# A change to a kernel

A Trainium2 kernel in raw Bass. Each change is traced through the code before it is run; then its result is given, and at the end why.

## The inputs

The reference program's inputs, by name, type and shape:

~~~text
x: float32 [2, 2048, 512]
ctx_1024: float32 [2, 154, 512]
itok_BxS2_4_31999: int32 [2, 154]
ctxb_2048x64: float32 [2, 154, 64]
mask_BxS2_ik0: int32 [2, 154]
L0_xattn_A: float32 [64, 64]
L0_xattn_Bmat: float32 [512, 64]
L0_xattn_Cmat: float32 [64, 512]
L0_xattn_W_in: float32 [512, 512]
L0_xattn_b_in: float32 [512]
L0_xattn_W_qkv: float32 [1536, 512]
L0_xattn_b_qkv: float32 [1536]
L0_xattn_W_o: float32 [512, 512]
L0_xattn_b_o: float32 [512]
L0_xattn_W_prog: float32 [512, 64]
L0_xattn_b_prog: float32 [512]
L0_xattn_g1: float32 [512]
L0_xattn_beta1: float32 [512]
L0_xattn_g2: float32 [512]
L0_xattn_beta2: float32 [512]
L1_xattn_Wq: float32 [512, 1024]
L1_xattn_bq: float32 [1024]
L1_xattn_Wk: float32 [512, 1024]
L1_xattn_bk: float32 [1024]
L1_xattn_Wv: float32 [512, 1024]
L1_xattn_bv: float32 [1024]
L1_xattn_Wo: float32 [1024, 512]
L1_xattn_bo: float32 [512]
L1_xattn_gamma: float32 [512]
L1_xattn_beta: float32 [512]
~~~

## The kernel

This version passes the check below. Parts that the changes do not touch are left out, as marked.

~~~python
from collections import Counter
from contextlib import ExitStack
import concourse.bass as bass
from concourse import mybir
F32 = mybir.dt.float32
F32R = mybir.dt.float32r
I32 = mybir.dt.int32
ALU = mybir.AluOpType
ACT = mybir.ActivationFunctionType
AX_X = mybir.AxisListType.X
P = 128
D = 512
KC = D // P
BATCH, SEQ = 2, 2048
TOKENS = BATCH * SEQ
BLOCK = 512
TILES = BLOCK // P
NBLK = TOKENS // BLOCK
BLK_PER_BATCH = SEQ // BLOCK
SLOTS = 2 * TILES
KEYS = 154
MAIN = P
REM = KEYS - MAIN
GAP = 32
CW = 2 * MAIN + 2 * GAP
HD = 64
PAIRW = 2 * KEYS
SECOND = MAIN + GAP
PW = SECOND + KEYS
STATE = 64
EPS = 1e-5
SCALE = 1.0 / 8.0
MASKED = 3.0e38
NO_KEY = 2.0e38
CHUNK = 16
CHUNKS = SEQ // CHUNK
ROUNDS = 2
SETTLED = 2.0 ** -18
def load_row(row):
    return row.rearrange("(a n) -> a n", a=1).broadcast_to([P, row.shape[0]])
PREV, CUR, NEXT = -1, 0, 1
TURN, AHEAD, VALUES, FILL, DRAIN, REFILL, STORE = range(7)
def layer0_places():
    steps = TILES * KC
    put = [(g - 2, AHEAD, "S", g) for g in range(steps)] + [(g, TURN, "PT", g) for g in range(steps)]
    put += [(g + 1, VALUES, "PV", g) for g in range(steps)]
    for t in range(TILES):
        end = KC * (t + 1)
        put += [(end, DRAIN, "ON", t), (end + 1, REFILL, "OT", t), (end + 2, REFILL, "WO", t), (end + 3, DRAIN, "RD", t),
                (end + 7, FILL, "YT", t), (end + 8, FILL, "U", t), (end + 4, STORE, "ST", t)]
    for j, (load, norm, turn) in enumerate(((0, 0, 1), (0, 1, 3), (0, 3, 5), (4, 7, 9))):
        put += [(load - steps, STORE, "LD", j), (norm - steps, STORE, "LN", j), (turn - steps, FILL, "XT", j)]
    put += [(g, FILL, "Q", c) for c, g in enumerate((10 - steps, 12 - steps, 15 - steps, 0))]
    return steps, put
def layer1_places():
    pairs = 2 * KC
    steps = TILES * pairs
    put = [(g - 2, AHEAD, "S", g) for g in range(steps)] + [(g, TURN, "PT", g) for g in range(steps)]
    put += [(g + 1, VALUES, "PV", g) for g in range(steps)]
    for o in range(2 * TILES):
        end = KC * (o + 1)
        put += [(end, DRAIN, "ON", o), (end + 1, REFILL, "OT", o), (end + 2, REFILL, "WO", o)]
        if o % 2:
            put += [(end + 3, DRAIN, "RD", o // 2), (end + 6, STORE, "ST", o // 2)]
    for j, (load, add, turn) in enumerate(((0, 4, 5), (0, 6, 7), (0, 8, 9), (6, 11, 12))):
        put += [(load - steps, STORE, "LD", j), (add - steps, FILL, "SS", j), (turn - steps, FILL, "XT", j)]
    put += [(g, FILL, "Q", c) for c, g in enumerate((13 - steps, 16 - steps, 20 - steps, 24 - steps, 28 - steps, 0, 3, 4))]
    return steps, put
class Plan:
    def __init__(self, steps, put):
        self.steps, self.put = steps, sorted(put, key=lambda x: (x[0], x[1]))
    def start(self):
        return [(kind, NEXT, idx) for step, _, kind, idx in self.put if step < 0]
    def items(self, first=False, last=False):
        at = []
        for rel in (PREV, CUR, NEXT):
            if (rel == PREV and first) or (rel == NEXT and last):
                continue
            for step, phase, kind, idx in self.put:
                here = step + rel * self.steps
                if 0 <= here < self.steps:
                    at.append((here, phase, kind, rel, idx))
        return [(kind, rel, idx) for _, _, kind, rel, idx in sorted(at, key=lambda x: (x[0], x[1]))]
    def end(self):
        return [(kind, CUR, idx) for step, _, kind, idx in self.put if step >= self.steps]
ALSO = {"SS": ("T",), "XT": ("T", "split"), "OT": ("T", "split"), "YT": ("T", "split"),
        "Q": ("G",), "U": ("G", "cat_read"), "WO": ("cat_read",)}
def counted(items, par):
    n = Counter()
    for kind, rel, idx in items:
        n[kind] += 1
        n.update(ALSO.get(kind, ()))
        if kind in ("LD", "ST"):
            n[kind, TILES * ((par + rel) % 2) + idx] += 1
    return n
class Item:
    def __init__(self, kind, blk, par, idx, seen, per=None, trip=0):
        self.kind, self.blk, self.par, self.idx = kind, blk, par, idx
        self.seen, self.per, self.trip = Counter(seen), per or {}, trip
    def done(self, x):
        return self.seen[x] + (self.per[x] * self.trip if self.per.get(x) else 0)
    def side(self, x):
        assert self.per.get(x, 0) % 2 == 0
        return self.seen[x] % 2
    @property
    def batch(self):
        return self.blk // BLK_PER_BATCH
    @property
    def tile(self):
        return self.blk * TILES + self.idx
    @property
    def slot(self):
        return TILES * self.par + self.idx
def walk(eng, plan):
    base = Counter()
    def straight(some, n, par):
        for kind, rel, idx in some:
            yield Item(kind, n + rel, (par + rel) % 2, idx, base)
            base.update(counted([(kind, rel, idx)], par))
    yield from straight(plan.start(), -1, 1)
    yield from straight(plan.items(first=True), 0, 0)
    body = plan.items()
    trips = (NBLK - 2) // 2
    per = counted(body, 1) + counted(body, 0)
    with eng.Fori(0, trips, 1) as i:
        seen = Counter(base)
        for half in range(2):
            n, par = 2 * i + (1 + half), (1 + half) % 2
            for kind, rel, idx in body:
                yield Item(kind, n + rel, (par + rel) % 2, idx, seen, per, i)
                seen.update(counted([(kind, rel, idx)], par))
    for x in per:
        base[x] += per[x] * trips
    yield from straight(plan.items(last=True), NBLK - 1, (NBLK - 1) % 2)
    yield from straight(plan.end(), NBLK - 1, (NBLK - 1) % 2)
def after(eng, sem, value):
    if isinstance(value, int) and value <= 0:
        return
    eng.wait_ge(sem, value)
class Chain:
    def __init__(self, eng, sem):
        self.eng, self.sem, self.n = eng, sem, 0
    def then(self, ins):
        self.n += 1
        ins.then_inc(self.sem, 1)
        self.eng.wait_ge(self.sem, self.n)
def product(nc, out, stationary, moving, start, stop):
    (sh, sl), (mh, ml) = stationary, moving
    nc.tensor.matmul(out, sh, mh, start=start, stop=False)
    nc.tensor.matmul(out, sh, ml, start=False, stop=False)
    return nc.tensor.matmul(out, sl, mh, start=False, stop=stop)
def build(nc, a, y_dram):
    scratch = nc.dram_tensor("x1_dram", (TOKENS, D), F32, kind="Internal").ap()
    with ExitStack() as ctx:
        sb, sem = makers(nc, ctx)
        keep = dict(
# ... lines 157 to 160 left out
            bank=[ctx.enter_context(nc.psum_tensor(f"bank{i}", [P, 512], F32)) for i in range(8)],
# ... lines 162 to 186 left out
def makers(nc, ctx):
    sb = lambda name, shape, dt: ctx.enter_context(nc.sbuf_tensor(name, shape, dt))
    sem = lambda name: ctx.enter_context(nc.semaphore(name))
    return sb, sem
# ... lines 191 to 194 left out
        wq=[sb(f"wq{tag}_{x}", [P, KC, width], F32R) for x in ("high", "low")],
        wo=[sb(f"wo{tag}_{x}", [P, pairs, D], F32R) for x in ("high", "low")],
# ... lines 197 to 202 left out
def evacuate_keys(nc, bank, l, u, bias):
# ... lines 204 to 211 left out
    return last
def evacuate_values(nc, bank, l, group, col):
    if group < BATCH:
        return nc.scalar.activation(l["vm"][:, group, col:col + D], bank[:], ACT.Copy)
# ... lines 216 to 222 left out
def context_columns(group):
    return slice(group * MAIN, group * MAIN + (MAIN if group < BATCH else 2 * GAP))
# ... lines 225 to 229 left out
def split_weight(nc, dve, l_pair, src, done):
    high, low = l_pair
    nc.vector.tensor_copy(high, src).then_inc(done[0], 1)
    done[1] += 1
    dve.wait_ge(done[0], done[1])
    nc.vector.tensor_tensor(low, src, high.bitcast(F32), ALU.subtract).then_inc(done[0], 1)
    done[1] += 1
def prepare_layer0(nc, ctx, sem, a, keep, l0):
    sb, _ = makers(nc, ctx)
    bank, ident = keep["bank"], keep["ident"]
    NQKV = 3 * KC
# ... lines 241 to 251 left out
    stats, mv = sb("ctx_stats", [P, 3, 6], F32), sb("ctx_mv", [P, 3, 2], F32)
    half, rstd = sb("ctx_minus_half", [P, 3], F32), sb("ctx_rstd", [P, 3], F32)
# ... lines 254 to 266 left out
    biases, filled, drained, split = sem("p_biases"), sem("p_filled"), sem("p_drained"), sem("p_split")
# ... lines 268 to 275 left out
    SMALL = 16 * 14
    block = ctx.enter_context(nc.Block())
    @block.sync
    def _(sp):
        sp.wait_ge(padded, 1)
        for b in range(BATCH):
            sp.dma_start(cx[:, b, :], a["ctx"][b, 0:MAIN, :]).then_inc(ctx_in, 16)
            sp.dma_start(cx[GAP * b:GAP * b + REM, 2, :], a["ctx"][b, MAIN:KEYS, :]).then_inc(ctx_in, 16)
        sp.dma_start(g1[:], load_row(a["g1"])).then_inc(row_in, 16)
        sp.dma_start(b1[:], load_row(a["beta1"])).then_inc(row_in, 16)
        wqkv = a["W_qkv"].rearrange("(m r p) n -> m p r n", p=P, r=KC)
        for m in (1, 2, 0):
            sp.dma_start(nat[:, KC * m:KC * m + KC, :], wqkv[m]).then_inc(w_in[m], 16)
        sp.dma_start(nat[:, NQKV:, :], a["W_o"].rearrange("(r p) n -> p r n", p=P)).then_inc(w_in[3], 16)
    @block.scalar
    def _(act):
# ... lines 292 to 306 left out
        for n, (kind, i) in enumerate(jobs):
# ... lines 308 to 335 left out
            elif kind == "bo":
                last = nc.scalar.activation(vbo[:], x[:], ACT.Copy)
            last.then_inc(drained, 1)
    @block.gpsimd
    def _(pool):
        nc.gpsimd.memset(cx[0:2 * GAP, 2, :], 0.0).then_inc(padded, 1)
        nc.gpsimd.memset(bm[:], 0.0).then_inc(padded, 1)
        nc.gpsimd.memset(ppr[:], 0.0).then_inc(padded, 1)
        nc.gpsimd.memset(ident[:], 0.0).then_inc(pool_step, 1)
        nc.gpsimd.memset(half[:], -0.5).then_inc(pool_step, 1)
        pool.wait_ge(pool_step, 2)
        nc.gpsimd.affine_select(out=ident[:], in_=ident[:], compare_op=ALU.not_equal, fill=1.0, base=0,
                                pattern=[[-1, P]], channel_multiplier=1).then_inc(consts, 1)
        nc.gpsimd.memset(ones[:], 1.0).then_inc(consts, 1)
        nc.gpsimd.memset(l0["kbd"][:], 0.0).then_inc(zeroed, 1)
        nc.gpsimd.memset(l0["vr"][:], 0.0).then_inc(zeroed, 1)
        pool.wait_ge(ctx_stats, 1)
        nc.gpsimd.tensor_tensor(rstd[:], mv[:, :, 1], half[:], ALU.pow).then_inc(pool_step, 1)
        pool.wait_ge(pool_step, 3)
        for g in range(3):
            w = MAIN if g < BATCH else 2 * GAP
            nc.gpsimd.tensor_scalar(cxn[0:w, g, :], cx[0:w, g, :], mv[0:w, g, 0:1], rstd[0:w, g:g + 1],
                                    ALU.subtract, ALU.mult).then_inc(ctx_normed, 1)
        pool.wait_ge(ctx_normed, 3)
        nc.gpsimd.memset(keep["hu"][0:STATE, :, :], 0.0).then_inc(pool_step, 1)
        pool.wait_ge(pool_step, 4)
        nc.gpsimd.memset(keep["hu"][STATE:P, :, 0:1], 0.0)
    @block.vector
    def _(dve):
        step = Chain(dve, dve_step)
        step.then(nc.vector.memset(mv[:], 1.0))
        dve.wait_ge(ctx_in, 64)
        for g in range(3):
            w = MAIN if g < BATCH else 2 * GAP
            step.then(nc.vector.bn_stats(stats[0:w, g, :], cx[0:w, g, :]))
            step.then(nc.vector.bn_aggr(mv[0:w, g, :], stats[0:w, g, :]))
        nc.vector.tensor_scalar(mv[:, :, 1], mv[:, :, 1], EPS, None, ALU.add).then_inc(ctx_stats, 1)
        dve.wait_ge(row_in, 32)
        for r in rows_order:
            dve.wait_ge(w_in[r // KC], 16)
            step.then(nc.vector.tensor_tensor_reduce(out=product_out[:], in0=nat[:, r, :], in1=b1[:], scale=1.0,
                                                     scalar=0.0, op0=ALU.mult, op1=ALU.add,
                                                     accum_out=wb[:, r:r + 1]))
            nc.vector.tensor_tensor(nat[:, r, :], nat[:, r, :], g1[:], ALU.mult).then_inc(scaled, 1)
            if r == NQKV - 1:
                dve.wait_ge(small_in, SMALL)
                nc.vector.tensor_tensor(wbias[:, KC:], bqkv[:, KC:], wb[:, KC:], ALU.add).then_inc(biases, 1)
        step.then(nc.vector.tensor_tensor(wbias[:, 0:KC], bqkv[:, 0:KC], wb[:, 0:KC], ALU.add))
        nc.vector.tensor_scalar(l0["nbq"][:], wbias[:, 0:KC], -SCALE, None, ALU.mult)
        dve.wait_ge(consts, 2)
        dve.wait_ge(biases, 1)
        for k in range(KC):
            nc.vector.tensor_scalar(vb_wide[:, k, :], ones[:], wbias[:, 2 * KC + k:2 * KC + k + 1], None,
                                    ALU.mult).then_inc(vb_ready, 1)
        done = [split, 0]
        dve.wait_ge(drained, after_job["wT", KC - 1])
        split_weight(nc, dve, [w[:] for w in l0["wq"]], wt[:, 0], done)
        dve.wait_ge(drained, after_job["wT", NQKV + KC - 1])
        split_weight(nc, dve, [w[:] for w in l0["wo"]], wt[:, 3], done)
        dve.wait_ge(drained, after_job["mean", 0])
        for b in range(BATCH):
            nc.vector.tensor_scalar(mean_wide[:, b, :], ones[0:64, :], mean[:, b:b + 1], None,
                                    ALU.mult).then_inc(mean_ready, 1)
        dve.wait_ge(drained, after_job["wu", 0])
        for c in range(KC):
            ins = nc.vector.tensor_scalar(wug[:, c, :], wur[:, c, :], g2[:, c:c + 1], None, ALU.mult)
            step.then(ins)
        split_weight(nc, dve, [w[:] for w in l0["wu"]], wug[:], done)
        for b in range(BATCH):
            dve.wait_ge(drained, after_job["mod", b])
            nc.vector.tensor_tensor(l0["mod"][:, b, :], l0["mod"][:, b, :], bp[:], ALU.add)
        dve.wait_ge(drained, after_job["bo", 0])
        nc.vector.tensor_tensor(l0["bo"][:], l0["bo"][:], vbo[:], ALU.add)
    @block.tensor
    def _(pe):
        pe.wait_ge(consts, 2)
        for n, (kind, i) in enumerate(jobs):
# ... lines 413 to 424 left out
            elif kind == "keys":
                if i == 0:
                    pe.wait_ge(drained, after_job["wT", 2 * KC - 1])
                for k in range(KC):
                    last = nc.tensor.matmul(x[:, 0:CW], wt[:, 1, k, P * i:P * i + P], ct[:, k, :],
                                            start=(k == 0), stop=(k == KC - 1))
            elif kind == "values":
                if i == 0:
                    pe.wait_ge(drained, after_job["wT", NQKV - 1])
                cols = context_columns(i)
                for k in range(KC):
# ... lines 436 to 453 left out
            elif kind == "ubias":
                pe.wait_ge(drained, after_job["wu", 0])
                for k in range(KC):
                    nc.tensor.matmul(x[:, 0:1], bm[:, k, :], b_in[:, k:k + 1], start=(k == 0), stop=False)
# ... lines 458 to 466 left out
def scan_and_prepare_layer1(nc, ctx, sem, a, keep, l1):
    sb, _ = makers(nc, ctx)
    bank, ident, hu, aa = keep["bank"], keep["ident"], keep["hu"], keep["aa"]
    U = l1["pairs"]
    W = U * P
# ... lines 472 to 484 left out
    split, filled, drained, wide_ready = sem("s_split"), sem("s_filled"), sem("s_drained"), sem("s_wide_ready")
# ... lines 486 to 489 left out
    SMALL = 16 * (4 + 7)
    SCAN_STEPS = ROUNDS * CHUNK
    before = hu[:, :, 0:SEQ].rearrange("p b (c s) -> p b c s", s=CHUNK)
# ... lines 493 to 495 left out
    def _(sp):
        sp.dma_start(stq[:], a["Wq"].rearrange("(k p) n -> p k n", p=P)).then_inc(wq_in, 16)
        sp.dma_start(sto[:], a["Wo"].rearrange("(k p) n -> p k n", p=P)).then_inc(wo_in, 16)
        sp.wait_ge(padded, 1)
        for b in range(BATCH):
            sp.dma_start(cx[:, b, :], a["ctx"][b, 0:MAIN, :]).then_inc(small_in, 16)
            sp.dma_start(cx[GAP * b:GAP * b + REM, 2, :], a["ctx"][b, MAIN:KEYS, :]).then_inc(small_in, 16)
        sp.dma_start(stk[:], a["Wk"].rearrange("(k p) n -> p k n", p=P)).then_inc(wk_in, 16)
        for b in range(BATCH):
            sp.dma_start(mask_in[:, b, :], load_row(a["mask"][b])).then_inc(small_in, 16)
        sp.dma_start(bk[:], a["bk"].rearrange("(c p) -> p c", p=P), allow_slow_non_contiguous=True).then_inc(small_in, 16)
        sp.dma_start(bv[:], a["bv"].rearrange("(c p) -> p c", p=P), allow_slow_non_contiguous=True).then_inc(small_in, 16)
        sp.dma_start(l1["nbq"][:], a["bq"].rearrange("(c p) -> p c", p=P), allow_slow_non_contiguous=True).then_inc(small_in, 16)
        sp.dma_start(l1["bo"][:], load_row(a["bo"])).then_inc(small_in, 16)
        sp.dma_start(l1["gamma"][:], load_row(a["gamma"])).then_inc(small_in, 16)
        sp.wait_ge(split, 2)
        sp.dma_start(stq[:], a["Wv"].rearrange("(k p) n -> p k n", p=P)).then_inc(wv_in, 16)
        sp.dma_start(l1["beta"][:], load_row(a["beta"])).then_inc(wv_in, 16)
        sp.wait_ge(wv_in, 32)
    @block.gpsimd
    def _(pool):
        nc.gpsimd.memset(cx[0:2 * GAP, 2, :], 0.0).then_inc(padded, 1)
        nc.gpsimd.memset(ones[:], 1.0).then_inc(consts, 1)
        nc.gpsimd.memset(l1["kbd"][:], 0.0).then_inc(zeroed, 1)
        nc.gpsimd.memset(l1["vr"][:], 0.0).then_inc(zeroed, 1)
    @block.tensor
    def _(pe):
        def scan_step(t, s):
            for b in range(BATCH):
                pe.wait_ge(h_ready, BATCH * s + b + 1)
                nc.tensor.matmul(bank[b][0:STATE, 0:CHUNKS], aa[:], before[:, b, :, bass.ds(t, 1)],
                                 start=True, stop=True).then_inc(z_ready, 1)
        with pe.Fori(0, ROUNDS, 1) as r:
            with pe.Fori(0, CHUNK, 1) as t:
                scan_step(t, r * CHUNK + t)
        pe.wait_ge(consts, 1)
        pe.wait_ge(goods_ready, 1)
        nc.tensor.matmul(bank[2][0:1, 0:1], good[:], ones[0:STATE, 0:1], start=True, stop=True).then_inc(goods_summed, 1)
        pe.wait_ge(flag_ready, 1)
        unsettled = pe.value_load(flag[0:1, 0:1], min_val=0, max_val=1)
        with pe.If(unsettled > 0):
            with pe.Fori(0, CHUNKS - ROUNDS, 1) as r:
                with pe.Fori(0, CHUNK, 1) as t:
                    scan_step(t, r * CHUNK + t + SCAN_STEPS)
        for n, (kind, i) in enumerate(jobs):
            after(pe, drained, n - 7)
            x = bank[n % 8]
            if kind == "ctxT":
                pe.wait_ge(small_in, SMALL)
                last = context_transposes(nc, x, cx, i, ident)
            elif kind == "keys":
                if i == 0:
                    pe.wait_ge(wk_in, 16)
                    pe.wait_ge(drained, after_job["ctxT", 2])
                for k in range(KC):
                    last = nc.tensor.matmul(x[:, 0:CW], stk[:, k, P * i:P * i + P], ct[:, k, :],
                                            start=(k == 0), stop=(k == KC - 1))
            elif kind == "values":
                group, part = i
                if i == (0, 0):
                    pe.wait_ge(wv_in, 32)
                cols = context_columns(group)
                for k in range(KC):
                    last = nc.tensor.matmul(x[0:cols.stop - cols.start, :], ct[:, k, cols], stq[:, k, D * part:D * part + D],
                                            start=(k == 0), stop=(k == KC - 1))
            elif kind == "bo":
                for k in range(U):
                    pe.wait_ge(wide_ready, k + 1)
                    last = nc.tensor.matmul(x[:], bv_wide[:, k % 4, :], sto[:, k, :], start=(k == 0), stop=(k == U - 1))
                    if k < U - 1:
                        last.then_inc(wide_used, 1)
            last.then_inc(filled, 1)
    @block.scalar
    def _(act):
        def scan_step(t, s):
            for b in range(BATCH):
                act.wait_ge(z_ready, BATCH * s + b + 1)
                nc.scalar.activation(state[0:STATE, b, :, bass.ds(t, 1)], bank[b][0:STATE, 0:CHUNKS].unsqueeze(2),
                                     ACT.Silu).then_inc(h_ready, 1)
        act.sem_inc(h_ready, BATCH)
        for r in range(ROUNDS):
            with act.Fori(0, CHUNK - 1, 1) as t:
                scan_step(t, t + r * CHUNK)
            if r == ROUNDS - 1:
                act.wait_ge(ends_kept, 1)
            scan_step(CHUNK - 1, CHUNK - 1 + r * CHUNK)
        act.wait_ge(flag_ready, 1)
        unsettled = act.value_load(flag[0:1, 0:1], min_val=0, max_val=1)
        with act.If(unsettled > 0):
            with act.Fori(0, CHUNKS - ROUNDS, 1) as r:
                with act.Fori(0, CHUNK, 1) as t:
                    scan_step(t, r * CHUNK + t + SCAN_STEPS)
        for n, (kind, i) in enumerate(jobs):
            act.wait_ge(filled, n + 1)
            x = bank[n % 8]
            if kind == "ctxT":
                cols = context_columns(i)
                w = cols.stop - cols.start
                last = nc.scalar.activation(ct[:, :, cols], x[:, 0:KC * w].rearrange("p (k c) -> p k c", k=KC), ACT.Copy)
            elif kind == "keys":
                if i == 0:
                    act.wait_ge(small_in, SMALL)
                    act.wait_ge(zeroed, 2)
                last = evacuate_keys(nc, x, l1, i, bk[:, i:i + 1])
            elif kind == "values":
                last = evacuate_values(nc, x, l1, i[0], D * i[1])
            elif kind == "bo":
                last = nc.scalar.activation(vbo[:], x[:], ACT.Copy)
            last.then_inc(drained, 1)
    @block.vector
    def _(dve):
        step = Chain(dve, dve_step)
        done = [split, 0]
        dve.wait_ge(wq_in, 16)
        split_weight(nc, dve, [w[:] for w in l1["wq"]], stq[:], done)
        dve.wait_ge(h_ready, BATCH + BATCH * (ROUNDS - 1) * CHUNK)
        nc.vector.tensor_copy(ends[:], state[0:STATE, :, :, CHUNK - 1]).then_inc(ends_kept, 1)
        dve.wait_ge(wo_in, 16)
        split_weight(nc, dve, [w[:] for w in l1["wo"]], sto[:], done)
        dve.wait_ge(small_in, SMALL)
        step.then(nc.vector.tensor_scalar(l1["nbq"][:], l1["nbq"][:], -SCALE, None, ALU.mult))
        for h, (dst, src, n) in enumerate(((0, 0, KEYS), (REM, 0, MAIN), (0, MAIN, REM))):
            nc.vector.tensor_scalar(l1["mask"][:, :, min(h, 1), dst:dst + n], mask_in[:, :, src:src + n], 0, MASKED,
                                    ALU.is_equal, ALU.mult)
        dve.wait_ge(h_ready, BATCH + BATCH * SCAN_STEPS)
        dve.wait_ge(ends_kept, 1)
        now = state[0:STATE, :, :, CHUNK - 1]
        step.then(nc.vector.tensor_tensor(diff[:], now, ends[:], ALU.subtract))
        step.then(nc.vector.tensor_tensor(diff[:], diff[:], diff[:], ALU.mult))
        step.then(nc.vector.tensor_tensor(ends[:], now, now, ALU.mult))
        step.then(nc.vector.tensor_reduce(limit[:], ends[:].rearrange("p b c -> p (b c)"), AX_X, ALU.max))
        step.then(nc.vector.tensor_scalar(limit[:], limit[:], SETTLED * SETTLED, None, ALU.mult))
        step.then(nc.vector.tensor_scalar(diff[:], diff[:], limit[:], None, ALU.is_le))
        nc.vector.tensor_reduce(good[:], diff[:].rearrange("p b c -> p (b c)"), AX_X, ALU.add).then_inc(goods_ready, 1)
        dve.wait_ge(goods_summed, 1)
        nc.vector.tensor_scalar(flag[:], bank[2][0:1, 0:1], float(STATE * BATCH * CHUNKS) - 0.5, None,
                                ALU.is_lt).then_inc(flag_ready, 1)
        dve.wait_ge(consts, 1)
        for k in range(U):
            after(dve, wide_used, k - 3)
            nc.vector.tensor_scalar(bv_wide[:, k % 4, :], ones[:], bv[:, k:k + 1], None, ALU.mult).then_inc(wide_ready, 1)
        dve.wait_ge(drained, after_job["bo", 0])
        nc.vector.tensor_tensor(l1["bo"][:], l1["bo"][:], vbo[:], ALU.add)
def run_layer(nc, ctx, sem, layer, keep, l, src_dram, dst_dram):
    sb, _ = makers(nc, ctx)
    name = lambda x: f"{x}_l{layer}"
    U = l["pairs"]
    hu, cc, ident = keep["hu"], keep["cc"], keep["ident"]
    ring = sb(name("ring"), [P, SLOTS, D], F32)
    xt = [sb(name(f"xT_{x}"), [P, KC, BLOCK], F32R) for x in ("high", "low")]
    qt = [sb(name(f"qT{i}"), [P, U, BLOCK], F32) for i in range(2)]
    probs = sb(name("probs"), [P, 2, PW], F32)
    pt = sb(name("probsT"), [P, 2, 3 * P], F32)
    heads = sb(name("heads"), [P, D], F32)
    cat = [sb(name(f"catT_{x}"), [P, KC, P], F32R) for x in ("high", "low")]
    least = sb(name("least"), [P, 4, 2], F32)
    sums = sb(name("sums"), [P, 2, 2 * KC], F32)
    inv = sb(name("inv"), [P, 2 * KC], F32)
    half = sb(name("minus_half"), [P, 1], F32)
    rstd = sb(name("rstd"), [P, 2, 2], F32)
    stats, mv = sb(name("stats"), [P, 2, 6], F32), sb(name("mv"), [P, 2, 2], F32)
    if layer == 0:
        xn = sb(name("xn"), [P, 2, D], F32)
        yn = sb(name("yn"), [P, D], F32)
    else:
        hs = sb(name("scan_tile"), [P, 2, P], F32)
        mask = sb(name("mask_now"), [P, 2, KEYS], F32)
    S, PT, O, T, G, W = keep["bank"][0:2], keep["bank"][2], keep["bank"][3], keep["bank"][4:6], keep["bank"][6], keep["bank"][7]
    slot_in = [sem(name(f"slot_in{i}")) for i in range(SLOTS)]
    slot_out = [sem(name(f"slot_out{i}")) for i in range(SLOTS)]
    s = {x: sem(name(x)) for x in (
        "pads", "tile_step", "tile_stats", "tile_rstd", "tile_normed", "bias_added", "hs_ready",
        "SS_filled", "XT_filled", "OT_filled", "YT_filled", "T_high", "T_drained", "G_filled", "G_drained", "scores_ready", "least_ready",
        "probs_ready", "pt_filled", "pt_drained", "pv_done", "inverses", "heads_ready", "cat_used",
        "W_drained", "out_step", "out_stats", "out_rstd", "out_normed", "out_pool", "out_ready", "mask_ready",
        "passed_dve", "passed_pool")}
    plan = Plan(*(layer0_places() if layer == 0 else layer1_places()))
    rows = lambda it: bass.ds(it.tile * P, P)
    hu_flat = hu[:].rearrange("p b s -> p (b s)")
    hu_cols = lambda it: bass.ds(it.tile * P + it.batch + 1, P)
    kbd = l["kbd"][:].rearrange("p b u c -> p (b u c)")
    vm = l["vm"][:].rearrange("p b c -> p (b c)")
# ... lines 678 to 680 left out
    def _(sp):
        for it in walk(sp, plan):
            if it.kind == "LD":
                stored = it.done(("ST", it.slot))
                if not isinstance(stored, int) or stored:
                    sp.wait_ge(slot_out[it.slot], 16 * stored)
                sp.dma_start(ring[:, it.slot, :], src_dram[rows(it), :]).then_inc(slot_in[it.slot], 16)
            elif it.kind == "ST":
                sp.wait_ge(s["out_ready"], it.done("ST") + 1)
                sp.dma_start(dst_dram[rows(it), :], ring[:, it.slot, :]).then_inc(slot_out[it.slot], 16)
        for i in range(SLOTS):
            sp.wait_ge(slot_out[i], 16 * (NBLK // 2))
    @block.tensor
    def _(pe):
        def transposes(it, chunk):
            after(pe, s["T_drained"], it.done("T") - 1)
            for k in range(KC):
                last = nc.tensor.transpose(T[it.side("T")][:, P * k:P * k + P], chunk(k), ident[:])
            last.then_inc(s[it.kind + "_filled"], 1)
        for it in walk(pe, plan):
            if it.kind == "SS":
                pe.wait_ge(s["hs_ready"], it.done("SS") + 1)
                after(pe, s["T_drained"], it.done("T") - 1)
                nc.tensor.matmul(T[it.side("T")][:], hs[:, it.side("SS"), :], cc[:], start=True, stop=True).then_inc(
                    s["SS_filled"], 1)
            elif it.kind == "XT":
                if layer == 0:
                    pe.wait_ge(s["tile_normed"], it.done("XT") + 1)
                    transposes(it, lambda k: xn[:, it.idx % 2, P * k:P * k + P])
                else:
                    pe.wait_ge(s["T_drained"], it.done("T"))
                    transposes(it, lambda k: ring[:, it.slot, P * k:P * k + P])
            elif it.kind == "Q":
                after(pe, s["T_drained"], it.done("T"))
                after(pe, s["G_drained"], it.done("G"))
                for k in range(KC):
                    last = product(nc, G[:], [w[:, k, P * it.idx:P * it.idx + P] for w in l["wq"]],
                                   [x[:, k, :] for x in xt], start=(k == 0), stop=(k == KC - 1))
                last.then_inc(s["G_filled"], 1)
            elif it.kind == "S":
                t, u = divmod(it.idx, U)
                if it.idx < U:
                    pe.wait_ge(s["G_drained"], it.done("G"))
                after(pe, s["probs_ready"], it.done("S") - 1)
                nc.tensor.matmul(S[it.idx % 2][:, 0:PAIRW], qt[it.par][:, u, P * t:P * t + P],
                                 kbd[:, bass.ds(it.batch * (U * PAIRW) + u * PAIRW, PAIRW)],
                                 start=True, stop=True).then_inc(s["scores_ready"], 1)
            elif it.kind == "PT":
                pe.wait_ge(s["probs_ready"], it.done("PT") + 1)
                after(pe, s["pt_drained"], it.done("PT"))
                side = it.idx % 2
                for n, col in enumerate((0, SECOND + REM, MAIN)):
                    last = nc.tensor.transpose(PT[:, P * n:P * n + P], probs[:, side, col:col + P], ident[:])
                last.then_inc(s["pt_filled"], 1)
            elif it.kind == "PV":
                u, side = it.idx % U, it.idx % 2
                first, col = it.idx % KC == 0, P * (it.idx % KC)
                pe.wait_ge(s["pt_drained"], it.done("PV") + 1)
                if first:
                    after(pe, s["heads_ready"], it.done("ON"))
                nc.tensor.matmul(O[:, col:col + P], pt[:, side, 2 * P:3 * P],
                                 vr[:, bass.ds(it.batch * (U * P) + u * P, P)], start=first, stop=False)
                for h in range(2):
                    last = nc.tensor.matmul(O[:, col + HD * h:col + HD * h + HD], pt[:, side, P * h:P * h + P],
                                            vm[:, bass.ds(it.batch * (U * P) + u * P + HD * h, HD)],
                                            start=False, stop=(it.idx % KC == KC - 1 and h == 1))
                last.then_inc(s["pv_done"], 1)
            elif it.kind == "OT":
                pe.wait_ge(s["heads_ready"], it.done("ON"))
                transposes(it, lambda k: heads[:, P * k:P * k + P])
            elif it.kind == "WO":
                part = it.idx % 2 if layer else 0
                pe.wait_ge(s["T_drained"], it.done("T"))
                if part == 0:
                    tile = it.done("WO") if layer == 0 else it.blk * TILES + it.idx // 2
                    after(pe, s["W_drained"], tile)
                for k in range(KC):
                    last = product(nc, W[:], [x[:, k, :] for x in cat], [w[:, KC * part + k, :] for w in l["wo"]],
                                   start=(k == 0 and part == 0), stop=(k == KC - 1 and (part == 1 or layer == 0)))
                last.then_inc(s["cat_used"], 1)
            elif it.kind == "YT":
                pe.wait_ge(s["out_normed"], it.done("YT") + 1)
                transposes(it, lambda k: yn[:, P * k:P * k + P])
            elif it.kind == "U":
                pe.wait_ge(s["T_drained"], it.done("T"))
                after(pe, s["G_drained"], it.done("G"))
                for k in range(KC):
                    last = product(nc, G[:, 0:P], [w[:, k, :] for w in l["wu"]],
                                   [x[:, k, :] for x in cat], start=(k == 0), stop=(k == KC - 1))
                last.then_inc(s["cat_used"], 1)
    @block.scalar
    def _(act):
        bank_T = [t[:].rearrange("p (k c) -> p k c", k=KC) for t in T]
        act.wait_ge(s["pads"], 1)
        for it in walk(act, plan):
            if it.kind in ("XT", "OT", "YT"):
                act.wait_ge(s[it.kind + "_filled"], it.done(it.kind) + 1)
                if it.kind == "XT":
                    after(act, s["G_filled"], it.done("Q"))
                    dst = xt[0][:, :, P * it.idx:P * it.idx + P]
                else:
                    after(act, s["cat_used"], it.done("cat_read"))
                    dst = cat[0][:]
                nc.scalar.activation(dst, bank_T[it.side("T")], ACT.Copy).then_inc(s["T_high"], 1)
            elif it.kind == "Q":
                act.wait_ge(s["G_filled"], it.done("Q") + 1)
                nc.scalar.activation(qt[it.par][:, it.idx, :], G[:], ACT.Identity, scale=-SCALE,
                                     bias=l["nbq"][:, it.idx:it.idx + 1]).then_inc(s["G_drained"], 1)
            elif it.kind == "U":
                act.wait_ge(s["cat_used"], it.done("cat_read") + 1)
                nc.scalar.activation(hu_flat[STATE:P, hu_cols(it)], G[STATE:P, 0:P], ACT.Identity,
                                     bias=l["ubias"][STATE:P]).then_inc(s["G_drained"], 1)
            elif it.kind == "S":
                side, o = it.idx % 2, it.idx // KC
                act.wait_ge(s["least_ready"], it.done("S") + 1)
                after(act, s["pt_filled"], it.done("S") - 1)
                for h in range(2):
                    col = 2 * (it.idx % KC) + h
                    last = nc.scalar.activation(probs[:, side, SECOND * h:SECOND * h + KEYS], S[side][:, KEYS * h:KEYS * h + KEYS],
                                                ACT.Exp, scale=-1.0, bias=least[:, it.idx % 4, h:h + 1],
                                                accum_out=sums[:, o % 2, col:col + 1])
                last.then_inc(s["probs_ready"], 1)
    @block.vector
    def _(dve):
        bank_T = [t[:].rearrange("p (k c) -> p k c", k=KC) for t in T]
        def statistics(which, x, step, count, ready):
            nc.vector.bn_stats(stats[:, which, :], x).then_inc(step, 1)
            dve.wait_ge(step, 2 * count + 1)
            dve.sem_inc(s["passed_dve"], 1)
            nc.vector.bn_aggr(mv[:, which, :], stats[:, which, :]).then_inc(step, 1)
            dve.wait_ge(step, 2 * count + 2)
            nc.vector.tensor_scalar(mv[:, which, 0:1], mv[:, which, 0:1], -1.0, None, ALU.mult)
            nc.vector.tensor_scalar(mv[:, which, 1:2], mv[:, which, 1:2], EPS, None, ALU.add).then_inc(ready, 1)
        for it in walk(dve, plan):
            if it.kind == "LN":
                dve.wait_ge(slot_in[it.slot], 16 * it.done(("LD", it.slot)))
                after(dve, s["tile_normed"], it.done("LN"))
                statistics(0, ring[:, it.slot, :], s["tile_step"], it.done("LN"), s["tile_stats"])
            elif it.kind == "SS":
                dve.wait_ge(slot_in[it.slot], 16 * it.done(("LD", it.slot)))
                dve.wait_ge(s["SS_filled"], it.done("SS") + 1)
                nc.vector.tensor_tensor(ring[:, it.slot, :], T[it.side("T")][:], ring[:, it.slot, :], ALU.add).then_inc(s["T_drained"], 1)
            elif it.kind in ("XT", "OT", "YT"):
                dve.wait_ge(s["T_high"], it.done("split") + 1)
                high, low = ([x[:, :, P * it.idx:P * it.idx + P] for x in xt] if it.kind == "XT" else [x[:] for x in cat])
                nc.vector.tensor_tensor(low, bank_T[it.side("T")], high.bitcast(F32), ALU.subtract).then_inc(s["T_drained"], 1)
            elif it.kind == "S":
                if layer == 1 and it.idx == 0:
                    after(dve, s["least_ready"], it.done("S"))
                    nc.vector.tensor_copy(mask[:].rearrange("p h k -> p (h k)"), l["mask"][:].rearrange("p b h k -> p (b h k)")[
                        :, bass.ds(it.batch * PAIRW, PAIRW)]).then_inc(s["mask_ready"], 1)
                    dve.wait_ge(s["mask_ready"], it.blk + 1)
                dve.wait_ge(s["scores_ready"], it.done("S") + 1)
                after(dve, s["probs_ready"], it.done("S") - 3)
                dve.sem_inc(s["passed_dve"], 1)
                bank_S = S[it.idx % 2]
                if layer == 0:
                    nc.vector.tensor_reduce(least[:, it.idx % 4, :], bank_S[:, 0:PAIRW].rearrange("p (h k) -> p h k", h=2),
                                            AX_X, ALU.min).then_inc(s["least_ready"], 1)
                else:
                    for h in range(2):
                        cols = bank_S[:, KEYS * h:KEYS * h + KEYS]
                        last = nc.vector.tensor_tensor_reduce(out=cols, in0=cols, in1=mask[:, h, :], scale=1.0, scalar=NO_KEY,
                                                              op0=ALU.add, op1=ALU.min, accum_out=least[:, it.idx % 4, h:h + 1])
                    last.then_inc(s["least_ready"], 1)
            elif it.kind == "PT":
                dve.wait_ge(s["pt_filled"], it.done("PT") + 1)
                after(dve, s["pv_done"], it.done("PT") - 1)
                nc.vector.tensor_copy(pt[:, it.idx % 2, :], PT[:, 0:3 * P]).then_inc(s["pt_drained"], 1)
            elif it.kind == "ON":
                dve.wait_ge(s["pv_done"], KC * (it.done("ON") + 1))
                nc.vector.reciprocal(inv[:], sums[:, it.idx % 2, :]).then_inc(s["inverses"], 1)
                dve.wait_ge(s["inverses"], it.done("ON") + 1)
                nc.vector.tensor_tensor(heads[:].rearrange("p (h d) -> p h d", d=HD), O[:].rearrange("p (h d) -> p h d", d=HD),
                                        inv[:].unsqueeze(2).to_broadcast([P, 2 * KC, HD]), ALU.mult).then_inc(s["heads_ready"], 1)
            elif it.kind == "RD":
                tile, x = it.done("RD"), ring[:, it.slot, :]
                dve.wait_ge(s["cat_used"], it.done("cat_read"))
                dve.wait_ge(s["bias_added"], tile + 1)
                nc.vector.tensor_tensor(x, W[:], x, ALU.add).then_inc(s["W_drained"], 1)
                dve.wait_ge(s["W_drained"], tile + 1)
                after(dve, s["out_normed"], tile)
                statistics(1, x, s["out_step"], tile, s["out_stats"])
    @block.gpsimd
    def _(pool):
        nc.gpsimd.memset(probs[:], 0.0)
        nc.gpsimd.memset(half[:], -0.5).then_inc(s["pads"], 1)
        pool.wait_ge(s["pads"], 1)
        def normalised(which, out, x, step, count, done):
            nc.gpsimd.tensor_tensor(rstd[:, which, 0:1], mv[:, which, 1:2], half[:], ALU.pow).then_inc(step, 1)
            pool.wait_ge(step, 2 * count + 1)
            nc.gpsimd.tensor_tensor(rstd[:, which, 1:2], mv[:, which, 0:1], rstd[:, which, 0:1], ALU.mult).then_inc(step, 1)
            pool.wait_ge(step, 2 * count + 2)
            if layer == 0:
                after(pool, *((s["YT_filled"], it.done("RD")) if which else (s["XT_filled"], it.done("LN") - 1)))
            pool.sem_inc(s["passed_pool"], 1)
            nc.gpsimd.tensor_scalar(out, x, rstd[:, which, 0:1], rstd[:, which, 1:2], ALU.mult, ALU.add).then_inc(done, 1)
        for it in walk(pool, plan):
            if it.kind == "LN":
                x = ring[:, it.slot, :]
                pool.wait_ge(s["tile_stats"], it.done("LN") + 1)
                normalised(0, xn[:, it.idx % 2, :], x, s["tile_rstd"], it.done("LN"), s["tile_normed"])
                pool.wait_ge(s["tile_normed"], it.done("LN") + 1)
                nc.gpsimd.tensor_tensor(x, x, l["bo"][:], ALU.add).then_inc(s["bias_added"], 1)
            elif it.kind == "SS":
                after(pool, s["SS_filled"], it.done("SS") - 1)
                nc.gpsimd.tensor_copy(hs[:, it.side("SS"), :], hu_flat[:, hu_cols(it)]).then_inc(s["hs_ready"], 1)
            elif it.kind == "XT" and layer == 1:
                x = ring[:, it.slot, :]
                pool.wait_ge(s["XT_filled"], it.done("XT") + 1)
                nc.gpsimd.tensor_tensor(x, x, l["bo"][:], ALU.add).then_inc(s["bias_added"], 1)
            elif it.kind == "RD":
                tile, x = it.done("RD"), ring[:, it.slot, :]
                pool.wait_ge(s["out_stats"], tile + 1)
                normalised(1, yn[:] if layer == 0 else x, x, s["out_rstd"], tile, s["out_normed"])
                pool.wait_ge(s["out_normed"], tile + 1)
                if layer == 0:
                    pool.sem_inc(s["passed_pool"], 1)
                    nc.gpsimd.tensor_tensor(x, x, l["mod"][:].rearrange("p b n -> p (b n)")[:, bass.ds(it.batch * D, D)],
                                            ALU.add).then_inc(s["out_ready"], 1)
                else:
                    nc.gpsimd.tensor_tensor(x, x, l["gamma"][:], ALU.mult).then_inc(s["out_pool"], 1)
                    pool.wait_ge(s["out_pool"], tile + 1)
                    nc.gpsimd.tensor_tensor(x, x, l["beta"][:], ALU.add).then_inc(s["out_ready"], 1)
_INS = {
    "x": "x", "ctx": "ctx_1024", "pp": "ctxb_2048x64", "mask": "mask_BxS2_ik0",
# ... lines 907 to 913 left out
def kernel(**inputs):
# ... lines 915 to 920 left out
    for short, name in _INS.items():
# ... lines 922 to 925 left out
        args[short] = nc.dram_tensor(f"in_{short}_dram", x.shape, _mybir.dt.from_np(x.dtype), kind="ExternalInput").ap()
    y = nc.dram_tensor("y_dram", (TOKENS, D), _mybir.dt.float32, kind="ExternalOutput").ap()
# ... lines 928 to 931 left out
~~~

## The check

Each version is built for the chip and then run in the instruction-level simulator with its race detector on. The run must end, and the outputs must be finite and agree with the reference within bounds. A version can fail by a data race, a semaphore race, a deadlock, NaN or inf, wrong values, a read of memory that it has not written, or a refusal by the build. The simulator fills memory that was never written with NaN and refuses most reads of bytes that still belong to an earlier tile. The race detector takes semaphore waits and drains, with what follows from them, as order. Queue order serves between TensorE's matmuls and transposes, except in the row-tile case below; on another engine it does not order a compute instruction's write after an earlier compute instruction's read, whatever the distance. It also counts as data races, when nothing orders them, two engines on one PSUM bank and 32-partition quadrant, reads included; two matmuls from different row tiles of one tiling mode into one bank and quadrant; and two Pool instructions in which different Q7 cores both read or both write the same 16 partitions, the cores being counted from each operand's start partition. A wait on an engine's compute instruction covers its earlier compute instructions. Most reads of SBUF or PSUM bytes last written under another tensor's name are refused, padding included.

## Change 1, to the kernel above

~~~diff
--- before.py
+++ after.py
@@ -39,18 +39,20 @@
 def load_row(row):
     return row.rearrange("(a n) -> a n", a=1).broadcast_to([P, row.shape[0]])
 PREV, CUR, NEXT = -1, 0, 1
-TURN, AHEAD, VALUES, FILL, DRAIN, REFILL, STORE = range(7)
+TURN, AHEAD, VALUES, LOW_X, LOW_CAT, FILL, DRAIN, REFILL, STORE = range(9)
 def layer0_places():
     steps = TILES * KC
     put = [(g - 2, AHEAD, "S", g) for g in range(steps)] + [(g, TURN, "PT", g) for g in range(steps)]
     put += [(g + 1, VALUES, "PV", g) for g in range(steps)]
     for t in range(TILES):
         end = KC * (t + 1)
-        put += [(end, DRAIN, "ON", t), (end + 1, REFILL, "OT", t), (end + 2, REFILL, "WO", t), (end + 3, DRAIN, "RD", t),
-                (end + 7, FILL, "YT", t), (end + 8, FILL, "U", t), (end + 4, STORE, "ST", t)]
-    for j, (load, norm, turn) in enumerate(((0, 0, 1), (0, 1, 3), (0, 3, 5), (4, 7, 9))):
-        put += [(load - steps, STORE, "LD", j), (norm - steps, STORE, "LN", j), (turn - steps, FILL, "XT", j)]
-    put += [(g, FILL, "Q", c) for c, g in enumerate((10 - steps, 12 - steps, 15 - steps, 0))]
+        put += [(end, DRAIN, "ON", t), (end + 1, REFILL, "OT", t), (end + 2, LOW_CAT, "OL", t), (end + 3, FILL, "WO", t),
+                (end + 4, DRAIN, "RD", t), (end + 5, DRAIN, "RN", t), (end + 5, STORE, "ST", t),
+                (end + 7, REFILL, "YT", t), (end + 8, LOW_CAT, "YL", t), (end + 8, REFILL, "U", t)]
+    for j, (load, norm, turn) in enumerate(((0, 0, 1), (0, 1, 3), (1, 5, 6), (5, 8, 9))):
+        put += [(load - steps, STORE, "LD", j), (norm - steps, STORE, "LN", j)]
+        put += [(turn - steps, FILL, "XT", j), (turn + 1 - steps, LOW_X, "XL", j)]
+    put += [(g, FILL, "Q", c) for c, g in enumerate((10 - steps, 12 - steps, 14 - steps, 0))]
     return steps, put
 def layer1_places():
     pairs = 2 * KC
@@ -59,12 +61,13 @@
     put += [(g + 1, VALUES, "PV", g) for g in range(steps)]
     for o in range(2 * TILES):
         end = KC * (o + 1)
-        put += [(end, DRAIN, "ON", o), (end + 1, REFILL, "OT", o), (end + 2, REFILL, "WO", o)]
+        put += [(end, DRAIN, "ON", o), (end + 1, REFILL, "OT", o), (end + 2, LOW_CAT, "OL", o), (end + 3, FILL, "WO", o)]
         if o % 2:
-            put += [(end + 3, DRAIN, "RD", o // 2), (end + 6, STORE, "ST", o // 2)]
-    for j, (load, add, turn) in enumerate(((0, 4, 5), (0, 6, 7), (0, 8, 9), (6, 11, 12))):
-        put += [(load - steps, STORE, "LD", j), (add - steps, FILL, "SS", j), (turn - steps, FILL, "XT", j)]
-    put += [(g, FILL, "Q", c) for c, g in enumerate((13 - steps, 16 - steps, 20 - steps, 24 - steps, 28 - steps, 0, 3, 4))]
+            put += [(end + 4, DRAIN, "RD", o // 2), (end + 5, DRAIN, "RN", o // 2), (end + 7, STORE, "ST", o // 2)]
+    for j, (load, add, turn) in enumerate(((0, 4, 5), (0, 6, 7), (0, 8, 9), (7, 11, 12))):
+        put += [(load - steps, STORE, "LD", j), (add - steps, FILL, "SS", j)]
+        put += [(turn - steps, FILL, "XT", j), (turn + 1 - steps, LOW_X, "XL", j)]
+    put += [(g, FILL, "Q", c) for c, g in enumerate((13 - steps, 17 - steps, 21 - steps, 25 - steps, 29 - steps, 0, 2, 4))]
     return steps, put
 class Plan:
     def __init__(self, steps, put):
@@ -83,7 +86,8 @@
         return [(kind, rel, idx) for _, _, kind, rel, idx in sorted(at, key=lambda x: (x[0], x[1]))]
     def end(self):
         return [(kind, CUR, idx) for step, _, kind, idx in self.put if step >= self.steps]
-ALSO = {"SS": ("T",), "XT": ("T", "split"), "OT": ("T", "split"), "YT": ("T", "split"),
+ALSO = {"SS": ("T", "drained"), "XT": ("T",), "OT": ("T",), "YT": ("T",),
+        "XL": ("split", "drained"), "OL": ("split", "drained"), "YL": ("split", "drained"),
         "Q": ("G",), "U": ("G", "cat_read"), "WO": ("cat_read",)}
 def counted(items, par):
     n = Counter()
@@ -651,7 +655,7 @@
     least = sb(name("least"), [P, 4, 2], F32)
     sums = sb(name("sums"), [P, 2, 2 * KC], F32)
     inv = sb(name("inv"), [P, 2 * KC], F32)
-    half = sb(name("minus_half"), [P, 1], F32)
+    fix = sb(name("ln_constants"), [P, 2, 2], F32)
     rstd = sb(name("rstd"), [P, 2, 2], F32)
     stats, mv = sb(name("stats"), [P, 2, 6], F32), sb(name("mv"), [P, 2, 2], F32)
     if layer == 0:
@@ -708,10 +712,10 @@
                     pe.wait_ge(s["tile_normed"], it.done("XT") + 1)
                     transposes(it, lambda k: xn[:, it.idx % 2, P * k:P * k + P])
                 else:
-                    pe.wait_ge(s["T_drained"], it.done("T"))
+                    pe.wait_ge(s["T_drained"], it.done("drained"))
                     transposes(it, lambda k: ring[:, it.slot, P * k:P * k + P])
             elif it.kind == "Q":
-                after(pe, s["T_drained"], it.done("T"))
+                after(pe, s["T_drained"], it.done("drained"))
                 after(pe, s["G_drained"], it.done("G"))
                 for k in range(KC):
                     last = product(nc, G[:], [w[:, k, P * it.idx:P * it.idx + P] for w in l["wq"]],
@@ -750,7 +754,7 @@
                 transposes(it, lambda k: heads[:, P * k:P * k + P])
             elif it.kind == "WO":
                 part = it.idx % 2 if layer else 0
-                pe.wait_ge(s["T_drained"], it.done("T"))
+                pe.wait_ge(s["T_drained"], it.done("drained"))
                 if part == 0:
                     tile = it.done("WO") if layer == 0 else it.blk * TILES + it.idx // 2
                     after(pe, s["W_drained"], tile)
@@ -762,7 +766,7 @@
                 pe.wait_ge(s["out_normed"], it.done("YT") + 1)
                 transposes(it, lambda k: yn[:, P * k:P * k + P])
             elif it.kind == "U":
-                pe.wait_ge(s["T_drained"], it.done("T"))
+                pe.wait_ge(s["T_drained"], it.done("drained"))
                 after(pe, s["G_drained"], it.done("G"))
                 for k in range(KC):
                     last = product(nc, G[:, 0:P], [w[:, k, :] for w in l["wu"]],
@@ -771,7 +775,7 @@
     @block.scalar
     def _(act):
         bank_T = [t[:].rearrange("p (k c) -> p k c", k=KC) for t in T]
-        act.wait_ge(s["pads"], 1)
+        act.wait_ge(s["pads"], 4)
         for it in walk(act, plan):
             if it.kind in ("XT", "OT", "YT"):
                 act.wait_ge(s[it.kind + "_filled"], it.done(it.kind) + 1)
@@ -805,12 +809,9 @@
         bank_T = [t[:].rearrange("p (k c) -> p k c", k=KC) for t in T]
         def statistics(which, x, step, count, ready):
             nc.vector.bn_stats(stats[:, which, :], x).then_inc(step, 1)
-            dve.wait_ge(step, 2 * count + 1)
+            dve.wait_ge(step, count + 1)
             dve.sem_inc(s["passed_dve"], 1)
-            nc.vector.bn_aggr(mv[:, which, :], stats[:, which, :]).then_inc(step, 1)
-            dve.wait_ge(step, 2 * count + 2)
-            nc.vector.tensor_scalar(mv[:, which, 0:1], mv[:, which, 0:1], -1.0, None, ALU.mult)
-            nc.vector.tensor_scalar(mv[:, which, 1:2], mv[:, which, 1:2], EPS, None, ALU.add).then_inc(ready, 1)
+            nc.vector.bn_aggr(mv[:, which, :], stats[:, which, :]).then_inc(ready, 1)
         for it in walk(dve, plan):
             if it.kind == "LN":
                 dve.wait_ge(slot_in[it.slot], 16 * it.done(("LD", it.slot)))
@@ -820,10 +821,10 @@
                 dve.wait_ge(slot_in[it.slot], 16 * it.done(("LD", it.slot)))
                 dve.wait_ge(s["SS_filled"], it.done("SS") + 1)
                 nc.vector.tensor_tensor(ring[:, it.slot, :], T[it.side("T")][:], ring[:, it.slot, :], ALU.add).then_inc(s["T_drained"], 1)
-            elif it.kind in ("XT", "OT", "YT"):
+            elif it.kind in ("XL", "OL", "YL"):
                 dve.wait_ge(s["T_high"], it.done("split") + 1)
-                high, low = ([x[:, :, P * it.idx:P * it.idx + P] for x in xt] if it.kind == "XT" else [x[:] for x in cat])
-                nc.vector.tensor_tensor(low, bank_T[it.side("T")], high.bitcast(F32), ALU.subtract).then_inc(s["T_drained"], 1)
+                high, low = ([x[:, :, P * it.idx:P * it.idx + P] for x in xt] if it.kind == "XL" else [x[:] for x in cat])
+                nc.vector.tensor_tensor(low, bank_T[it.side("drained")], high.bitcast(F32), ALU.subtract).then_inc(s["T_drained"], 1)
             elif it.kind == "S":
                 if layer == 1 and it.idx == 0:
                     after(dve, s["least_ready"], it.done("S"))
@@ -858,23 +859,30 @@
                 dve.wait_ge(s["cat_used"], it.done("cat_read"))
                 dve.wait_ge(s["bias_added"], tile + 1)
                 nc.vector.tensor_tensor(x, W[:], x, ALU.add).then_inc(s["W_drained"], 1)
+            elif it.kind == "RN":
+                tile, x = it.done("RN"), ring[:, it.slot, :]
                 dve.wait_ge(s["W_drained"], tile + 1)
                 after(dve, s["out_normed"], tile)
                 statistics(1, x, s["out_step"], tile, s["out_stats"])
     @block.gpsimd
     def _(pool):
         nc.gpsimd.memset(probs[:], 0.0)
-        nc.gpsimd.memset(half[:], -0.5).then_inc(s["pads"], 1)
-        pool.wait_ge(s["pads"], 1)
+        for row, col, value in ((0, 0, 0.0), (0, 1, EPS), (1, 0, -1.0), (1, 1, -0.5)):
+            nc.gpsimd.memset(fix[:, row, col:col + 1], value).then_inc(s["pads"], 1)
+        pool.wait_ge(s["pads"], 4)
         def normalised(which, out, x, step, count, done):
-            nc.gpsimd.tensor_tensor(rstd[:, which, 0:1], mv[:, which, 1:2], half[:], ALU.pow).then_inc(step, 1)
-            pool.wait_ge(step, 2 * count + 1)
-            nc.gpsimd.tensor_tensor(rstd[:, which, 1:2], mv[:, which, 0:1], rstd[:, which, 0:1], ALU.mult).then_inc(step, 1)
-            pool.wait_ge(step, 2 * count + 2)
+            nc.gpsimd.tensor_tensor(rstd[:, which, :], mv[:, which, :], fix[:, 0, :], ALU.add).then_inc(step, 1)
+            pool.wait_ge(step, 4 * count + 1)
+            nc.gpsimd.tensor_tensor(rstd[:, which, 1:2], rstd[:, which, 1:2], fix[:, 1, 1:2], ALU.pow).then_inc(step, 1)
+            pool.wait_ge(step, 4 * count + 2)
+            nc.gpsimd.tensor_tensor(rstd[:, which, 0:1], rstd[:, which, 0:1], rstd[:, which, 1:2], ALU.mult).then_inc(step, 1)
+            pool.wait_ge(step, 4 * count + 3)
+            nc.gpsimd.tensor_tensor(rstd[:, which, 0:1], rstd[:, which, 0:1], fix[:, 1, 0:1], ALU.mult).then_inc(step, 1)
+            pool.wait_ge(step, 4 * count + 4)
             if layer == 0:
-                after(pool, *((s["YT_filled"], it.done("RD")) if which else (s["XT_filled"], it.done("LN") - 1)))
+                after(pool, *((s["YT_filled"], it.done("RN")) if which else (s["XT_filled"], it.done("LN") - 1)))
             pool.sem_inc(s["passed_pool"], 1)
-            nc.gpsimd.tensor_scalar(out, x, rstd[:, which, 0:1], rstd[:, which, 1:2], ALU.mult, ALU.add).then_inc(done, 1)
+            nc.gpsimd.tensor_scalar(out, x, rstd[:, which, 1:2], rstd[:, which, 0:1], ALU.mult, ALU.add).then_inc(done, 1)
         for it in walk(pool, plan):
             if it.kind == "LN":
                 x = ring[:, it.slot, :]
@@ -889,8 +897,8 @@
                 x = ring[:, it.slot, :]
                 pool.wait_ge(s["XT_filled"], it.done("XT") + 1)
                 nc.gpsimd.tensor_tensor(x, x, l["bo"][:], ALU.add).then_inc(s["bias_added"], 1)
-            elif it.kind == "RD":
-                tile, x = it.done("RD"), ring[:, it.slot, :]
+            elif it.kind == "RN":
+                tile, x = it.done("RN"), ring[:, it.slot, :]
                 pool.wait_ge(s["out_stats"], tile + 1)
                 normalised(1, yn[:] if layer == 0 else x, x, s["out_rstd"], tile, s["out_normed"])
                 pool.wait_ge(s["out_normed"], tile + 1)
~~~

### Trace

1. Hunks in order.
 - Phases gain `LOW_X` and `LOW_CAT`, both ahead of `FILL`.
 - `layer0_places`: new items XL, OL, YL, RN; WO, RD, ST, YT, U, LD, LN, XT and Q move.
 - `layer1_places`: XL, OL, RN are new; WO, RD, ST, LD and Q move.
 - `ALSO`: "T" counts fills, and the new "drained" counts drains.
 - `half` becomes `fix` [P,2,2].
 - PE waits on `T_drained` for XT (layer 1), Q, WO and U use `done("drained")`.
 - ACT waits `pads` >= 4.
 - `statistics` drops two scalar ops and one wait.
 - The DVE low split moves to XL/OL/YL and takes `side("drained")`.
 - RD is cut into RD and RN.
 - Pool: four memsets, four ops on `rstd` in `normalised`, and RN in place of RD.

2. Does drain order equal fill order on the two T banks? Layer 0, steps mod 16.
 - Fills: 1 XT0, OT3; 3 XT1, YT2; 5 OT0; 6 XT2; 7 YT3; 9 XT3, OT1; 11 YT0; 13 OT2; 15 YT1.
 - Drains: 2 XL0, OL3; 4 XL1, YL2; 6 OL0; 7 XL2; 8 YL3; 10 XL3, OL1; 12 YL0; 14 OL2; 0 YL1.
 - At step 6, OL0 (LOW_CAT) precedes the XT2 fill (FILL). At step 7, XL2 (LOW_X) precedes YT3 (REFILL).
 The two sequences are identical, so the drain with index n has the parity of fill n.

3. Same for layer 1, mod 32.
 - Fills: SS4, XT5, OT5, SS6, XT7, SS8, XT9, OT9, SS11, XT12, OT13, then OT17, 21, 25, 29 and 1.
 - Drains: SS4; 6 XL, OL, then SS6 in FILL; 8 XL, SS8; 10 XL, OL; SS11; 13 XL; 14 OL; then each OT one step later.
 The order matches again. The SS add still reads `T[it.side("T")]`; at every SS item all earlier fills are drained, so T and drained agree. Per block T is 12 in layer 0 and 16 in layer 1; the body holds two blocks, so the evenness assertion in `side` holds.

4. Can `after(pe, s["T_drained"], it.done("T") - 1)` overwrite a live bank or deadlock? Fill n needs n-1 drains, so fill n-2 has been read by DVE, and that split waited on `T_high`, so ACT has read it too. In program order at most one undrained fill stands before any new fill: OT at step 5 of layer 1 has only XT5 pending, and SS6 follows XL and OL. No fill waits for a later item.

5. Operands read through `done("drained")`. Layer 0 Q0 at 10 FILL follows XL3 at 10 LOW_X. Layer 1 Q0 at 13 FILL follows XL3 at 13 LOW_X. WO at end+3 follows OL at end+2. U at end+8 REFILL follows YL at end+8 LOW_CAT. Layer 1 XT at 5, 7, 9, 12 follows SS at 4, 6, 8, 11, whose ring add increments `T_drained`. All required drains are inside the count.

6. Might a delayed low split overwrite halves a product still reads? XL relies on the wait ACT made at XT, `after(act, s["G_filled"], it.done("Q"))`. A Q between XT and XL would break that. Layer 0 pairs 1/2, 3/4, 6/7, 9/10 against Q at 10, 12, 14, 0: none lies between. Layer 1 pairs 5/6 to 12/13 against 13, 17, 21, 25, 29, 0, 2, 4: none. For `cat` in layer 0 the order is WO3 at 3, YT2 at 3, U2 at 4, OT0 at 5, WO0 at 7, YT3 at 7, U3 at 8, OT1 at 9; each reader precedes the next writer, and no reader stands between a fill and its low split. The wrap (WO2, YT1 at 15; U1 at 0; OT3 at 1) has that form too. Layer 1 has OT end+1, OL end+2, WO end+3, OT end+5. Closed by the `cat_used` wait feeding `T_high`.

7. Query timing. Layer 0 Q3 at 0 comes before S3 at 1; layer 1 Q5, Q6, Q7 at 0, 2, 4 come before S5, S6, S7 at 3, 4, 5. `G_drained >= done("G")` covers them. U1 at step 0 REFILL comes after Q3 at FILL and waits for its drain. XT0 of the following block is at 1 or 5, after the last Q.

8. W bank. RD at end+4 waits `cat_used >= done("cat_read")`, which includes WO at end+3. At step 4 of layer 0, U2 is REFILL and RD3 is DRAIN, so RD does not count U2 and PE has no reversed order. The next WO, at end+7, waits `W_drained`. In layer 1 the part-0 WO waits on the tile number `blk * TILES + idx // 2`, met by preceding RDs.

9. Ring slots. Layer 0: ST at end+5 is 9, 13, 1, 5 (mod 16); LD j=2 is at 1 and j=3 at 5, both STORE, the same phase. Which comes first? `items` appends PREV before NEXT and the sort is stable, so ST is first and `done(("ST", slot))` includes it. Layer 1: ST3 at 39 becomes 7 and LD3 is at 7, with the same result. LN3 at 8 and SS3 at 11 follow their loads with the `slot_in` wait. LD0 precedes LN0 in `put`.

10. RN. It waits `W_drained >= tile + 1`, so `bn_stats` sees the summed ring. ST at end+5 STORE follows RN at end+5 DRAIN in layer 0. The `yn` reuse wait `YT_filled >= done("RN")`: RN of t+1 is at end+9, YT of t at end+7, so it is reachable and sufficient. For `xn`, LN at 0, 1, 5, 8 and XT at 1, 3, 6, 9: LN2 needs XT0, LN3 needs XT1, both earlier.

11. Removed DVE work. The step semaphore now gets one increment per call and the wait is `count + 1`. Does the dropped wait expose `stats` or `mv`? Next writes follow `tile_normed >= count` or `out_normed >= count`. Those increments come after Pool waited for `bn_aggr` and after its only `mv` read, so both buffers are free.

12. Pool arithmetic. rstd = (mean+0, var+EPS); col 1 to the power -0.5; col 0 times col 1; col 0 times -1. Output is x*rstd[1] + rstd[0], the same value as before. Four increments per call, with waits 4*count+1 to +4: call 0 uses 1..4, call 1 uses 5..8. The next call's first write follows the wait on the preceding `tensor_scalar`. All operands are fp32 SBUF from partition 0, so the Q7 cores match. `fix` is wholly written before `pads` >= 4, and the `probs` memset stands before those increments. Growth is 12 bytes per partition.

13. Start and end. `start()` emits the negative items in order, XL after XT; `end()` emits OL, WO, RD, RN, YT, YL, U sorted. First and last bodies drop PREV and NEXT, so no fill is left without its drain.

14. Weighing: no fault was found. The riskiest access is `bank_T[it.side("drained")]`, closed by the matched orders in steps 2 and 3; next is the ST/LD tie, closed by the stable sort. The forecast is a pass.

Verdict before the run: it passes the check (chance of passing: 91 in 100).

### Result

The version passed the check.

## Why change 1 passed

A near version failed with a data race:

~~~text
RaceCondition: Single-core race (core 0)
READ(catT_high_l0) without proper synchronization with prior op WRITE(catT_high_l0) which is Activation instruction #92, but this READ is only synchronized with Activation instructions through #91.
Prior Instruction I-2878 : ACT Activation wait:S[OT_filled_l0]>=1 out=[dt.float32r@catT_high_l0_set:[[512, 128], [1, 512]]] in=[dt.float32@bank5_set:[[512, 128], [1, 512]], 0, 1, 0] func=ActivationFunctionType.Copy  update:S[T_high_l0]++1
[cut]
~~~

From that version to this one:

~~~diff
--- before.py
+++ after.py
@@ -40,5 +40,5 @@
     return row.rearrange("(a n) -> a n", a=1).broadcast_to([P, row.shape[0]])
 PREV, CUR, NEXT = -1, 0, 1
-TURN, AHEAD, VALUES, FILL, DRAIN, REFILL, STORE = range(7)
+TURN, AHEAD, VALUES, LOW_X, LOW_CAT, FILL, DRAIN, REFILL, STORE = range(9)
 def layer0_places():
     steps = TILES * KC
@@ -47,10 +47,10 @@
     for t in range(TILES):
         end = KC * (t + 1)
-        put += [(end, DRAIN, "ON", t), (end + 1, REFILL, "OT", t), (end + 2, VALUES, "OL", t), (end + 3, FILL, "WO", t),
+        put += [(end, DRAIN, "ON", t), (end + 1, REFILL, "OT", t), (end + 2, LOW_CAT, "OL", t), (end + 3, FILL, "WO", t),
                 (end + 4, DRAIN, "RD", t), (end + 5, DRAIN, "RN", t), (end + 5, STORE, "ST", t),
-                (end + 7, REFILL, "YT", t), (end + 8, VALUES, "YL", t), (end + 8, REFILL, "U", t)]
-    for j, (load, norm, turn) in enumerate(((0, 0, 1), (0, 1, 3), (0, 3, 5), (4, 7, 9))):
+                (end + 7, REFILL, "YT", t), (end + 8, LOW_CAT, "YL", t), (end + 8, REFILL, "U", t)]
+    for j, (load, norm, turn) in enumerate(((0, 0, 1), (0, 1, 3), (1, 5, 6), (5, 8, 9))):
         put += [(load - steps, STORE, "LD", j), (norm - steps, STORE, "LN", j)]
-        put += [(turn - steps, FILL, "XT", j), (turn + 1 - steps, VALUES, "XL", j)]
+        put += [(turn - steps, FILL, "XT", j), (turn + 1 - steps, LOW_X, "XL", j)]
     put += [(g, FILL, "Q", c) for c, g in enumerate((10 - steps, 12 - steps, 14 - steps, 0))]
     return steps, put
@@ -62,10 +62,10 @@
     for o in range(2 * TILES):
         end = KC * (o + 1)
-        put += [(end, DRAIN, "ON", o), (end + 1, REFILL, "OT", o), (end + 2, VALUES, "OL", o), (end + 3, FILL, "WO", o)]
+        put += [(end, DRAIN, "ON", o), (end + 1, REFILL, "OT", o), (end + 2, LOW_CAT, "OL", o), (end + 3, FILL, "WO", o)]
         if o % 2:
             put += [(end + 4, DRAIN, "RD", o // 2), (end + 5, DRAIN, "RN", o // 2), (end + 7, STORE, "ST", o // 2)]
     for j, (load, add, turn) in enumerate(((0, 4, 5), (0, 6, 7), (0, 8, 9), (7, 11, 12))):
         put += [(load - steps, STORE, "LD", j), (add - steps, FILL, "SS", j)]
-        put += [(turn - steps, FILL, "XT", j), (turn + 1 - steps, VALUES, "XL", j)]
+        put += [(turn - steps, FILL, "XT", j), (turn + 1 - steps, LOW_X, "XL", j)]
     put += [(g, FILL, "Q", c) for c, g in enumerate((13 - steps, 17 - steps, 21 - steps, 25 - steps, 29 - steps, 0, 2, 4))]
     return steps, put
~~~

The easiest thing to break was the order in which DVE drains the two T banks. `T_high` is one counter, and a split waits on it with `it.done("split") + 1`, so split n is tied to copy n. The drain order must therefore equal the fill order, a requirement that comes from the code.

XT (FILL) and OT (REFILL) share a step. Their splits share the next one, where XL is NEXT and OL is CUR. In the near version both had phase VALUES, so the stable sort over `for rel in (PREV, CUR, NEXT)` put OL first. In layer 0's first body, four start XTs plus XT0, XT1 and XT2 make seven fills, so OT0 is the eighth, on bank5. OL0 came after six splits and waited for `T_high` >= 7, which is XT2's copy, then read `cat[0]`. That fits the message: `OT_filled_l0` >= 1, bank5, a read covered only through #91 when the write is #92. The reader is likely the OL0 subtract, since the message does not print it.

Now `LOW_X` sorts before `LOW_CAT`. At step 10 XL3 precedes OL1, matching XT3 and OT1 at step 9. XT2 also moved to step 6, so OT0 is filled and drained before it. Layer 1 had the same tie at steps 6 and 10 (not run), and the same phases settle it.

On a chip. No chip run of this version is shown, and a pass in the simulator leaves that open.

The trace in hindsight. The forecast was right. Steps 2 and 3 decided it: they list both sequences, including "10 XL3, OL1", and recounting gives the same orders, with 12 fills per block in layer 0 and 16 in layer 1. Step 14 rightly named `bank_T[it.side("drained")]` as the riskiest access; the same match of orders also keeps the `T_high` wait pointing at the right copy, which is where the near version broke. The pass agrees with the ST/LD tie of step 9 and with the dropped waits of step 11. No step rested on left-out lines.

To carry over. When a fill and its drain become separate scheduled items tied by one running count, list both orders for each body. Check items with equal step and phase, where the stable sort lets CUR go before NEXT.
